# A change to a kernel

A Trainium2 kernel in raw Bass. Each change is traced through the code before it is run; then its result is given, and at the end why.

## The reference

~~~python
import numpy as np
import jax
import jax.numpy as jnp
def _softmax(x, axis=-1):
    return jax.nn.softmax(x, axis=axis)
def _gelu(x):
    return jax.nn.gelu(x, approximate=True)
def _silu(x):
    return jax.nn.silu(x)
def _sigmoid(x):
    return jax.nn.sigmoid(x)
def _layernorm(x, axis=-1, eps=1e-05):
    m = jnp.mean(x, axis=axis, keepdims=True)
    v = jnp.var(x, axis=axis, keepdims=True)
    return (x - m) / jnp.sqrt(v + eps)
def _scatter_add(tgt, idx, src, axis=0):
    return tgt.at[idx].add(src)
def _segment_sum(src, seg, n):
    return jax.ops.segment_sum(src, seg, n)
kernel_name = 'mk_gnn_ffn_d1_gnn_r32_0053bd'
def setup_inputs(seed: int=0):
    np.random.seed(seed)
    _w = jnp.asarray
    def _rec_inputs():
        import jax
        import jax.numpy as jnp
        _gk = jax.random.key(seed)
        x = -6.415e-05 + 1 * jax.random.normal(jax.random.fold_in(_gk, 1), (625, 512), jnp.float32)
        src = jax.random.randint(jax.random.fold_in(_gk, 2), (20000,), 0, 625, jnp.int32)
        dst = jax.random.randint(jax.random.fold_in(_gk, 3), (20000,), 0, 625, jnp.int32)
        _o = jnp.argsort(dst, stable=True)
        src = src[_o]
        dst = dst[_o]
        edge_type_8 = jax.random.randint(jax.random.fold_in(_gk, 12), (20000,), 0, 8, jnp.int32)
        return (x, src, dst, edge_type_8)
    x, src, dst, edge_type_8 = _rec_inputs()
    def _L0_gnn_setup():
        import jax, jax.numpy as jnp
        import numpy as np
        N = 625
        E = 5000
        D = 512
        R = 8
        key = jax.random.key(seed)
        ks = jax.random.split(key, 8)
        inp = {'input': jax.random.normal(ks[0], (N, D), dtype=jnp.float32), 'heads': jax.random.randint(ks[1], (E,), 0, N), 'tails': jax.random.randint(ks[2], (E,), 0, N), 'rel': jax.random.randint(ks[3], (E,), 0, R), 'W_self': jax.random.normal(ks[4], (D, D), dtype=jnp.float32) * 0.03, 'b_self': jnp.zeros((D,), dtype=jnp.float32), 'W_rel': jax.random.normal(ks[5], (2 * R, D, D), dtype=jnp.float32) * 0.03, 'b_rel': jnp.zeros((2 * R, D), dtype=jnp.float32)}
        return inp
    _L0_gnn_all = _L0_gnn_setup()
    _L0_gnn_in = {k: v for k, v in _L0_gnn_all.items() if k in ('W_self', 'b_self', 'W_rel', 'b_rel')}
    del _L0_gnn_all
    def _L0_ffn_setup():
        import jax, jax.numpy as jnp
        import numpy as np
        TOP_K = 2
        key = jax.random.key(seed)
        ks = jax.random.split(key, 4)
        b, t, d, e, h = (2, 64, 512, 8, 1024)
        scale = 0.02
        return {'x': jax.random.normal(ks[0], (b, t, d), dtype=jnp.float32), 'router_w': jax.random.normal(ks[1], (e, d), dtype=jnp.float32) * scale, 'router_b': jnp.zeros((e,), dtype=jnp.float32), 'fc1_w': jax.random.normal(ks[2], (e, 2 * h, d), dtype=jnp.float32) * scale, 'fc1_b': jnp.zeros((e, 2 * h), dtype=jnp.float32), 'fc2_w': jax.random.normal(ks[3], (e, d, h), dtype=jnp.float32) * scale, 'fc2_b': jnp.zeros((e, d), dtype=jnp.float32)}
    _L0_ffn_all = _L0_ffn_setup()
    _L0_ffn_in = {k: v for k, v in _L0_ffn_all.items() if k in ('router_w', 'router_b', 'fc1_w', 'fc1_b', 'fc2_w', 'fc2_b')}
    del _L0_ffn_all
    return {'x': x, 'src': src, 'dst': dst, 'edge_type_8': edge_type_8, 'L0_gnn_W_self': _L0_gnn_in['W_self'], 'L0_gnn_b_self': _L0_gnn_in['b_self'], 'L0_gnn_W_rel': _L0_gnn_in['W_rel'], 'L0_gnn_b_rel': _L0_gnn_in['b_rel'], 'L0_ffn_router_w': _L0_ffn_in['router_w'], 'L0_ffn_router_b': _L0_ffn_in['router_b'], 'L0_ffn_fc1_w': _L0_ffn_in['fc1_w'], 'L0_ffn_fc1_b': _L0_ffn_in['fc1_b'], 'L0_ffn_fc2_w': _L0_ffn_in['fc2_w'], 'L0_ffn_fc2_b': _L0_ffn_in['fc2_b']}
def reference(x, src, dst, edge_type_8, L0_gnn_W_self, L0_gnn_b_self, L0_gnn_W_rel, L0_gnn_b_rel, L0_ffn_router_w, L0_ffn_router_b, L0_ffn_fc1_w, L0_ffn_fc1_b, L0_ffn_fc2_w, L0_ffn_fc2_b):
    import jax
    import jax.numpy as jnp
    def _L0_gnn_ref(input, heads, tails, rel, W_self, b_self, W_rel, b_rel):
        import jax, jax.numpy as jnp
        import numpy as np
        N = 625
        E = 5000
        D = 512
        R = 8
        h_self = input @ W_self.T + b_self
        H_all = jnp.einsum('rod,nd->rno', W_rel, input) + b_rel[:, None, :]
        msg_to_heads = H_all[rel, tails]
        msg_to_tails = H_all[rel + R, heads]
        agg = jax.ops.segment_sum(msg_to_heads, heads, num_segments=N) + jax.ops.segment_sum(msg_to_tails, tails, num_segments=N)
        return jax.nn.relu(h_self + agg)
    def _L0_ffn_ref(x, router_w, router_b, fc1_w, fc1_b, fc2_w, fc2_b):
        import jax, jax.numpy as jnp
        import numpy as np
        TOP_K = 2
        n_experts = router_w.shape[0]
        temp = 1.0
        logits = (jnp.einsum('btd,ed->bte', x, router_w) + router_b) / temp
        topk_val, topk_idx = jax.lax.top_k(logits, TOP_K)
        weights = jax.nn.softmax(topk_val, axis=-1)
        onehot = jax.nn.one_hot(topk_idx, n_experts, dtype=x.dtype)
        cw = jnp.einsum('btk,btke->bte', weights, onehot)
        h = jnp.einsum('btd,efd->btef', x, fc1_w) + fc1_b
        h1, h2 = jnp.split(h, 2, axis=-1)
        a = jax.nn.silu(h1) * h2
        y = jnp.einsum('bteh,edh->bted', a, fc2_w) + fc2_b
        out = jnp.einsum('bted,bte->btd', y, cw)
        return out
    x = x + _L0_gnn_ref(_layernorm(x, axis=-1), src, dst, edge_type_8, L0_gnn_W_self, L0_gnn_b_self, L0_gnn_W_rel, L0_gnn_b_rel)
    x = x + _L0_ffn_ref(_layernorm(x, axis=-1)[None], L0_ffn_router_w, L0_ffn_router_b, L0_ffn_fc1_w, L0_ffn_fc1_b, L0_ffn_fc2_w, L0_ffn_fc2_b)[0]
    return x
_drawn_inputs = setup_inputs
def setup_inputs(seed=0):
    import zlib
    import numpy as np
    out = dict(_drawn_inputs(seed))
    spreads = {'L0_gnn_b_self': (0.0, 0.448),
     'L0_gnn_b_rel': (0.0, 0.1),
     'L0_ffn_router_b': (0.0, 0.8),
     'L0_ffn_fc1_b': (0.0, 0.8),
     'L0_ffn_fc2_b': (0.0, 0.467)}
    factors = {'L0_ffn_router_w': 3.222, 'L0_ffn_fc1_w': 4.455, 'L0_ffn_fc2_w': 4.466}
    for name, (base, spread) in spreads.items():
        noise = np.random.default_rng([zlib.crc32(name.encode()), seed]).standard_normal(out[name].shape)
        drawn = base * np.exp(spread * noise) if base else spread * noise
        out[name] = jnp.asarray(drawn.astype(out[name].dtype))
    for name, factor in factors.items():
        out[name] = (out[name] * factor).astype(out[name].dtype)
    return out
~~~

## The kernel

This version passes the check below. Parts that the changes do not touch are left out, as marked.

~~~python
from contextlib import ExitStack
import concourse.bass as bass
from concourse import mybir
F32 = mybir.dt.float32
F16 = mybir.dt.float16
I32 = mybir.dt.int32
U32 = mybir.dt.uint32
ACT = mybir.ActivationFunctionType
ALU = mybir.AluOpType
AX_X = mybir.AxisListType.X
P = 128
NODES = 625
D = 512
KD = D // P
NT = (NODES + P - 1) // P
PADDED = NT * P
LAST = NODES - (NT - 1) * P
EDGES = 20000
RELS = 8
EXPERTS = 8
HID = 1024
KH = HID // P
EP = 125
EC = EDGES // EP
EDGE_CHUNKS = (EDGES + NT * (P - 1)) // P
COLS_PER_REL = EC // RELS
COLS_PER_TILE = COLS_PER_REL // NT
RING = 20
HALF = RING // 2
SEG = 2 * COLS_PER_REL
TAIL = EDGE_CHUNKS - 4 * SEG
assert TAIL == 1 and SEG == 2 * RING
CH = 1024
REL_CHUNKS = 2
GNN_CHUNKS = REL_CHUNKS * (2 * RELS + 1)
# ... lines 36 to 42 stand in the diff
SA = 16.0
LN_EPS = 1e-5
def build(nc, x, src, dst, rel, gnn_w, b_self, b_rel, router_w, router_b, ffn_w, fc1_b, fc2_b, out):
    with ExitStack() as ctx:
        def sb(name, shape, dt):
            return ctx.enter_context(nc.sbuf_tensor(name, shape, dt))
        def sem(name):
            return ctx.enter_context(nc.semaphore(name))
        x_sb = sb("x_sb", [P, NT, D], F32)
        xT_hi = sb("xT_hi", [P, KD, PADDED], F16)
        xT_lo = sb("xT_lo", [P, KD, PADDED], F16)
        w_raw = sb("w_raw", [P, RAW, CH], F32)
        w_hi = sb("w_hi", [P, SLOTS, CH], F16)
        w_lo = sb("w_lo", [P, SLOTS, CH], F16)
        def self_sb(t):
            return (w_hi[:, KH + t, :] if t < 4 else w_lo[:, KH, :]).bitcast(F32)
# ... lines 59 to 71 left out
        edge_in = edge_part(3, I32)
        edge_t = edge_part(2, I32)
        edge_l = edge_part(2, I32)
        tile_f = edge_part(2, F32)
        place = edge_part(2, F32)
        place_i = edge_part(2, I32)
        lo_i = edge_part(2, I32)
# ... lines 79 to 85 left out
        wset = ((w_hi, w_lo), (w_hi2, w_lo2))
        xr_hi = part(NT * D).rearrange("p (t n) -> p t n", t=NT)
        xr_lo = part(NT * D).rearrange("p (t n) -> p t n", t=NT)
# ... lines 89 to 95 left out
        acc = part(2 * NT * D).bitcast(F32).rearrange("p (t n) -> p t n", t=NT)
        y_sb = part(2 * D).bitcast(F32)
        cwT = part(2 * PADDED).bitcast(F32)[0:EXPERTS, :]
        in_pass = part(2 * NT * EXPERTS * NT).bitcast(F32)\
            .rearrange("p (c e t) -> p c e t", c=NT, e=EXPERTS)
        xn = sb("xn", [P, 2, D], F32)
        b_rel_sb = sb("b_rel_sb", [2 * RELS, D], F32)
        rel_hot = sb("rel_hot", [P, 2, EDGE_CHUNKS, RELS], F16)
        count = sb("count", [P, NT, 2 * RELS], F32)
        b_self_row = w_lo[:, KH + 1, :].bitcast(F32)
        ident = sb("ident", [P, P], F32)
# ... lines 107 to 110 left out
        before = sb("before", [P, P], F32)
# ... lines 112 to 119 left out
        pad_i = sb("pad_i", [P, 2, NT], I32)
# ... lines 121 to 127 left out
        bank_i = sb("bank_i", [1, 2, EDGE_CHUNKS + 3], I32)
        code_i = sb("code_i", [P, EDGE_CHUNKS], I32)
        part_i = sb("part_i", [P, 2, EDGE_CHUNKS], I32)
# ... lines 131 to 148 left out
        pos = sb("pos", [P, NT, EXPERTS], F32)
        cw_a = sb("cw_a", [P, NT, EXPERTS], F32)
        cw = sb("cw", [P, NT, EXPERTS], F32)
        np_f = sb("np_f", [P, EXPERTS], F32)
# ... lines 153 to 160 stand in the diff
        b1_s = sb("b1_s", [P, EXPERTS * 2 * KH], F32)
        b2 = sb("b2", [EXPERTS, D], F32)
        ps = ctx.enter_context(nc.psum_tensor("ps", [P, 8, 512], F32))
        ps_flat = ps[:, :, :].rearrange("p b n -> p (b n)")
        rows_dram = nc.dram_tensor("rows_dram", [2 * RELS * PADDED, 2 * D], F16, kind="Internal").ap()
        y_dram = nc.dram_tensor("y_dram", [(PASSES + NT - 1) * P, D], F32, kind="Internal").ap()
# ... lines 167 to 171 left out
        s_raw = [sem(f"w_raw_loaded{s}") for s in range(RAW)]
        s_const = sem("consts_ready")
        s_pool = sem("pool_chain")
# ... lines 175 to 177 left out
        s_xn = sem("xn_ready")
        s_xT = sem("xn_transposed")
        s_xhi = sem("xT_hi_ready")
# ... lines 181 to 186 stand in the diff
        s_hot = sem("sort_hot_ready")
        s_sorted = sem("column_sorted")
        s_dec = sem("list_decoded")
# ... lines 190 to 208 left out
        s_cw = sem("cw_ready")
        s_cwt = sem("cw_transposed")
        s_cwc = sem("cwT_copied")
        s_b2 = sem("bias2_summed")
        s_acc = sem("acc_started")
# ... lines 214 to 216 left out
        s_xrh = sem("xr_hi_ready")
        s_xrl = sem("xr_lo_ready")
# ... lines 219 to 228 left out
        s_y = sem("y_ready")
        s_yst = sem("y_stored")
        s_yfree = sem("y_free")
# ... lines 232 to 240 left out
        def pairs(eng, expert):
            with eng.Fori(0, EXPERTS // 2 - 1) as i:
                expert(2 * i, 0, False)
                expert(2 * i + 1, 1, False)
# ... lines 245 to 260 stand in the diff
                sp.dma_start(edge_in[0:EP, n, :], a.rearrange("(p c) -> p c", c=EC)).then_inc(s_edges, 16)
            sp.dma_start(x_sb[:, 0:NT - 1, :],
                         x[0:(NT - 1) * P, :].rearrange("(t p) d -> p t d", p=P)).then_inc(s_x, 16)
            sp.wait_ge(s_xpad, 1)
            sp.dma_start(x_sb[0:LAST - 1, NT - 1, :], x[(NT - 1) * P:NODES - 1, :]).then_inc(s_x, 16)
            sp.dma_start(x_sb[LAST - 1:LAST, NT - 1, :], x[NODES - 1:NODES, :]).then_inc(s_x, 16)
            def load_gnn(chunk, slot):
                sp.dma_start(w_raw[:, slot, :], gnn_w[bass.ds(chunk, 1), :, :].rearrange("a p c -> p (a c)"))\
                    .then_inc(s_raw[slot], 16)
            load_gnn(0, 0)
            load_gnn(1, 1)
            sp.dma_start(b_rel_sb[:, :], b_rel).then_inc(s_brel, 16)
            sp.wait_ge(s_const, 4)
            for n in range(2):
                sp.dma_start(y_dram[0:PASSES * P, :].rearrange("(t p) c -> p t c", p=P)[:, :, n * D // 2:(n + 1) * D // 2],
                             zeros[:, :].bitcast(F32).rearrange("p (a c) -> p a c", a=1)
                             .to_broadcast([P, PASSES, D // 2])).then_inc(s_yzero, 16)
            sp.dma_start(b_self_row[:, :], b_self.to_broadcast([P, D])).then_inc(s_small, 16)
            sp.dma_start(rw_raw[:, :], router_w).then_inc(s_small, 16)
            sp.dma_start(rb_row[:, :], router_b.to_broadcast([P, EXPERTS])).then_inc(s_small, 16)
            sp.dma_start(b1[:, :], fc1_b).then_inc(s_small, 16)
            sp.dma_start(b2[:, :], fc2_b).then_inc(s_small, 16)
            def relation(r, q):
                sp.wait_ge(s_wlo, 2 * r + 2)
                load_gnn(2 * r + 2, 2 * (1 - q))
                load_gnn(2 * r + 3, 2 * (1 - q) + 1)
                sp.wait_ge(s_rlo, NT * (r + 1))
                sp.dma_start(rows_by_rel[:, bass.ds(r, 1), :, :].rearrange("p r t c -> p (r t) c"),
                             rows_out[:, q, :, :]).then_inc(s_store[q], 16)
# ... lines 290 to 301 stand in the diff
                    sp.dma_start(out[t * P:(t + 1) * P, :], acc[:, t, :]).then_inc(s_out, 16)
                else:
                    sp.dma_start(out[t * P:NODES - 1, :], acc[0:LAST - 1, t, :]).then_inc(s_out, 16)
                    sp.dma_start(out[NODES - 1:NODES, :], acc[LAST - 1:LAST, t, :]).then_inc(s_out, 16)
            sp.wait_ge(s_store[0], 16 * RELS)
            sp.wait_ge(s_store[1], 16 * RELS)
            sp.wait_ge(s_out, 16 * (NT + 1))
        @block.gpsimd
        def _(pool):
            links = [0]
            def link(ins):
                links[0] += 1
                ins.then_inc(s_pool, 1)
                pool.wait_ge(s_pool, links[0])
            link(pool.memset(ident[:, :], 0.0))
            pool.affine_select(out=ident[:, :], in_=ident[:, :], compare_op=ALU.not_equal, fill=1.0, base=0,
# ... lines 318 to 329 left out
            def gather(l, slot):
                pool.indirect_dma_start(gathered[:, slot, :], None, rows_dram[0:(l + 1) * RELS * PADDED, :],
                                        bass.IndirectOffsetOnAxis(ap=ring_idx[:, slot:slot + 1], axis=0))\
                    .then_inc(s_gat[slot], 16)
            def gather_half(l, a, h, batch, summed):
                if summed is not None:
                    pool.wait_ge(s_seg, summed)
                    pool.sem_inc(s_idx, 1)
                at = l * EDGE_CHUNKS + RING * a + HALF * h
                pool.tensor_copy(ring_idx[:, HALF * h:HALF * h + HALF],
                                 row_idx[:, :, :].rearrange("p l c -> p (l c)")[:, bass.ds(at, HALF)])\
                    .then_inc(s_idx, 1)
                pool.wait_ge(s_idx, batch)
                pool.sem_inc(s_pool, 1)
# ... lines 344 to 346 left out
            for l in range(2):
# ... lines 348 to 354 left out
                first = base + 2 * (1 + l)
                with pool.Fori(1, turns) as a:
                    for h in range(2):
                        gather_half(l, a, h, 4 * a + (first - 4 + 2 * (h + 1)),
                                    RING * a + (l * EDGE_CHUNKS - RING + HALF * (h + 1)))
                if l == 1:
                    pool.wait_ge(s_seg, EDGE_CHUNKS)
                pool.tensor_copy(ring_idx[:, RING:RING + 1],
# ... lines 363 to 380 stand in the diff
                        pool.wait_ge(s_done, 1)
                    pool.indirect_dma_start(w_raw[:, t % RAW, n * D:(n + 1) * D], None, y_dram[0:PASSES * P, :],
                                            bass.IndirectOffsetOnAxis(ap=y_idx[:, n, t:t + 1], axis=0))\
                        .then_inc(s_ygat[t], 16)
        @block.scalar
        def _(act):
            def split_hi(slot, raw, loaded, to=w_hi):
                act.wait_ge(s_raw[raw], loaded)
                act.activation(to[:, slot, :], w_raw[:, raw, :], ACT.Copy, scale=SW).then_inc(s_whi, 1)
            def layer_norm_part(n):
                act.wait_ge(s_var, n + 1)
                act.activation(std[:, :], rstd[:, :], ACT.Sqrt).then_inc(s_std, 1)
                for t in range(NT):
                    act.wait_ge(s_xT, NT * n + t + 1)
                    act.activation(xT_hi[:, :, t * P:(t + 1) * P],
                                   ps[:, 5 + t % 2, :].rearrange("p (k m) -> p k m", k=KD),
                                   ACT.Copy, scale=SX).then_inc(s_xhi, 1)
                    if n == 1:
                        act.activation(xr_hi[:, t, :], xn[:, t % 2, :], ACT.Copy, scale=SX).then_inc(s_xrh, 1)
# ... lines 400 to 403 left out
            act.activation(rw_hi[:, :], rw_raw[:, :], ACT.Copy, scale=SW).then_inc(s_rwh, 1)
            def relation(r, q, i):
                for t in range(NT):
                    if t >= NT - 2:
                        slot = 2 * (1 - q) + t - (NT - 2)
                        if t == NT - 2 and not (isinstance(r, int) and r == 0):
# ... lines 410 to 412 left out
                    if t == 0 and not (isinstance(i, int) and i == 0):
                        act.wait_ge(s_store[q], 16 * i)
                    act.activation(rows_out[:, q, t, 0:D], ps[:, 5 + (q + t) % 2, :], ACT.Copy,
                                   scale=SH / (SX * SW)).then_inc(s_rhi, 1)
            relation(0, 0, 0)
            relation(1, 1, 0)
            with act.Fori(1, RELS) as i:
                relation(2 * i, 0, i)
                relation(2 * i + 1, 1, i)
            for t in range(NT):
                act.wait_ge(s_tr, 2 * RELS * NT + t + 1)
                act.activation(self_sb(t), ps[:, 5 + t % 2, :], ACT.Copy, scale=1.0 / (SX * SW))\
                    .then_inc(s_self, 1)
            def split_ffn(e, n, parity):
                used = GNN_CHUNKS // RAW + (1 if n % RAW < GNN_CHUNKS % RAW else 0)
                split_hi(n, n % RAW, 48 * e + 16 * (n // RAW + used + 1), wset[parity][0])
            for j in range(KH):
                split_ffn(0, j, 0)
            layer_norm_part(1)
            for j in range(KH, SLOTS):
                split_ffn(0, j, 0)
# ... lines 434 to 436 left out
            act.sem_inc(s_y, 1)
            def expert(e, parity, last):
                def one(e, c, q, main):
                    split = main and not last
# ... lines 441 to 448 stand in the diff
                        for j in range(4 * g, 4 * g + 4):
                            act.activation(silu[:, j, :], ps[:, 2 + 2 * g, (j % 4) * P:(j % 4 + 1) * P], ACT.Silu,
                                           bias=b1[:, bass.ds(2 * KH * e + j, 1)], scale=1.0 / (SX * SW))\
                                .then_inc(s_silu, 1)
# ... lines 453 to 460 stand in the diff
                passes(act, mybir.EngineType.Activation, e, one)
            pairs(act, expert)
        @block.vector
        def _(dve):
# ... lines 465 to 469 left out
            def split_lo(slot, raw, hi_count, hi=w_hi, lo=w_lo):
                dve.wait_ge(s_whi, hi_count)
                dve.scalar_tensor_tensor(out=lo[:, slot, :], in0=w_raw[:, raw, :], scalar=SW,
                                         in1=hi[:, slot, :], op0=ALU.mult, op1=ALU.subtract)\
                    .then_inc(s_wlo, 1)
            def layer_norm_part(n):
                for t in range(NT):
# ... lines 477 to 479 left out
                    ins = dve.bn_stats(stats[:, t, :], x_sb[:, t, :])
# ... lines 481 to 484 left out
                dve.tensor_scalar(rstd[:, :], mv[:, :, 1], LN_EPS, None, ALU.add).then_inc(s_var, 1)
                dve.wait_ge(s_std, n + 1)
                link(dve.reciprocal(rstd[:, :], std[:, :]))
                def normalise(t):
                    if t >= 2:
                        dve.wait_ge(s_xT, NT * n + t - 1)
                        if n == 1:
                            dve.wait_ge(s_xrl, t - 1)
                    dve.tensor_scalar(xn[:, t % 2, :], x_sb[:, t, :], mv[:, t, 0:1], rstd[:, t:t + 1],
                                      ALU.subtract, ALU.mult).then_inc(s_xn, 1)
                def low(t):
                    dve.wait_ge(s_xhi, NT * n + t + 1)
                    dve.scalar_tensor_tensor(
                        out=xT_lo[:, :, t * P:(t + 1) * P],
                        in0=ps[:, 5 + t % 2, :].rearrange("p (k m) -> p k m", k=KD), scalar=SX,
                        in1=xT_hi[:, :, t * P:(t + 1) * P], op0=ALU.mult, op1=ALU.subtract)\
                        .then_inc(s_xlo, 1)
                    if n == 1:
                        dve.wait_ge(s_xrh, t + 1)
                        dve.scalar_tensor_tensor(out=xr_lo[:, t, :], in0=xn[:, t % 2, :], scalar=SX,
                                                 in1=xr_hi[:, t, :], op0=ALU.mult, op1=ALU.subtract)\
                            .then_inc(s_xrl, 1)
                for t in range(NT):
                    normalise(t)
                    if t >= 1:
                        low(t - 1)
                low(NT - 1)
            dve.memset(x_sb[96:P, NT - 1, :], 0.0).then_inc(s_xpad, 1)
            layer_norm_part(0)
            split_lo(0, 0, 1)
            split_lo(1, 1, 2)
# ... lines 516 to 525 left out
            link(dve.tensor_scalar(rel_f[E, :], rel_f[E, :], 256.0, 1.0, ALU.mult, ALU.add))
            for l in range(2):
                dve.tensor_tensor(packed[E, l, :, 1], place[E, l, :], rel_f[E, :], ALU.add)
# ... lines 529 to 532 left out
            for l in range(2):
                for b in range(NT):
                    ins = dve.tensor_tensor_scan(running[E, l, b, :], ones[E, :], in_bucket[E, l, b, :], 0.0,
                                                 ALU.mult, ALU.add)
# ... lines 537 to 541 left out
            link(dve.tensor_scalar(pad_f[:, :, :], total, float(P - 1), None, ALU.add))
# ... lines 543 to 545 left out
            for l in range(2):
                ins = dve.tensor_tensor_scan(pad_end[:, l, :], ones[:, 0:NT], pad_f[:, l, :], 0.0, ALU.mult, ALU.add)
# ... lines 548 to 588 left out
            def relation(r, q, first, second):
                for t in range(NT):
# ... lines 591 to 601 left out
                    dve.scalar_tensor_tensor(out=rows_out[:, q, t, D:2 * D], in0=ps[:, 5 + (q + t) % 2, :],
                                             scalar=SH / (SX * SW), in1=rows_out[:, q, t, 0:D],
                                             op0=ALU.mult, op1=ALU.subtract).then_inc(s_rlo, 1)
# ... lines 605 to 627 left out
            with dve.Fori(half + 1, RELS) as i:
# ... lines 629 to 634 left out
            for j in range(KH):
                split_lo(j, j % RAW, GNN_CHUNKS + j + 1)
            dve.wait_ge(s_rwh, 1)
            dve.scalar_tensor_tensor(out=rw_lo[:, :], in0=rw_raw[:, :], scalar=SW, in1=rw_hi[:, :],
                                     op0=ALU.mult, op1=ALU.subtract).then_inc(s_rwl, 1)
            dve.tensor_scalar(b1_s[:, :], b1[:, :], SX * SW, None, ALU.mult)
            dve.wait_ge(s_self, NT)
            for t in range(NT):
                ins = dve.tensor_tensor(self_sb(t), self_sb(t), b_self_row[:, :], ALU.add)
            link(ins)
            with dve.Fori(0, 4) as i:
# ... lines 646 to 650 left out
            dve.tensor_scalar(count[:, :, :], ps[:, 7, COUNTS:COUNTS + 2 * RELS * NT].rearrange(
                "p (t r) -> p t r", t=NT), SH, None, ALU.mult).then_inc(s_cnt, 1)
# ... lines 653 to 656 left out
            for t in range(NT):
                ins = dve.scalar_tensor_tensor(out=self_sb(t), in0=ps[:, t, :], scalar=1.0 / SH,
                                               in1=self_sb(t), op0=ALU.mult, op1=ALU.add)
            link(ins)
            for t in range(NT):
                ins = dve.scalar_tensor_tensor(out=x_sb[:, t, :], in0=self_sb(t), scalar=0.0,
# ... lines 663 to 670 stand in the diff
                                               scalar=1.0 / (SX * SW), in1=rb_row[:, :],
                                               op0=ALU.mult, op1=ALU.add)
            link(ins)
# ... lines 674 to 678 left out
            dve.tensor_tensor(soft[:, 0, :], top[:, :, 1], top[:, :, 0], ALU.subtract).then_inc(s_dif, 1)
            link(ins)
            link(dve.tensor_copy(top_if[:, :, :], top_i[:, :, :]))
            for e in range(EXPERTS):
                dve.scalar_tensor_tensor(out=hot1[:, :, e], in0=top_if[:, :, 0], scalar=float(e),
                                         in1=valid[:, :], op0=ALU.is_equal, op1=ALU.mult)
                ins = dve.scalar_tensor_tensor(out=hot2[:, :, e], in0=top_if[:, :, 1], scalar=float(e),
                                               in1=valid[:, :], op0=ALU.is_equal, op1=ALU.mult)
            link(ins)
            link(dve.tensor_tensor(mask[:, :, :], hot1[:, :, :], hot2[:, :, :], ALU.add))
            link(dve.tensor_copy(cum[:, 0, :], mask[:, 0, :]))
            for t in range(1, NT):
                link(dve.tensor_tensor(cum[:, t, :], cum[:, t - 1, :], mask[:, t, :], ALU.add))
            dve.sem_inc(s_cum, 1)
            dve.wait_ge(s_exp, 1)
            link(dve.tensor_scalar(soft[:, 0, :], soft[:, 1, :], 1.0, None, ALU.add))
            link(dve.reciprocal(soft[:, 2, :], soft[:, 0, :]))
            link(dve.tensor_tensor(soft[:, 3, :], soft[:, 1, :], soft[:, 2, :], ALU.mult))
# ... lines 697 to 700 left out
            dve.tensor_tensor(cw_a[:, :, :], hot1[:, :, :], by_tile(soft[:, 2, :]), ALU.mult)
            link(dve.tensor_tensor(cw[:, :, :], hot2[:, :, :], by_tile(soft[:, 3, :]), ALU.mult))
            dve.tensor_tensor(cw[:, :, :], cw[:, :, :], cw_a[:, :, :], ALU.add).then_inc(s_cw, 1)
# ... lines 704 to 706 left out
            link(dve.tensor_scalar(np_f[:, :], total, float(P - 1), None, ALU.add))
            link(dve.tensor_copy(np_i[:, :], np_f[:, :]))
            link(dve.tensor_scalar(np_i[:, :], np_i[:, :], 7, None, ALU.logical_shift_right))
# ... lines 710 to 718 stand in the diff
                                          op0=ALU.add, op1=ALU.mult))
            for c in range(NT):
                ins = dve.tensor_scalar(in_pass[:, c, :, :], cum[:, :, :].rearrange("p t e -> p e t"),
                                        -1.0 - P * c, None, ALU.add)
            link(ins)
            dve.sem_inc(s_plan, 1)
            def rows_of_tokens():
                link(dve.tensor_scalar(np_f[:, :], first_f[:, :], float(P), None, ALU.mult))
                link(dve.tensor_tensor(pos[:, :, :], pos[:, :, :], by_expert(np_f[:, :]), ALU.add))
                link(dve.tensor_tensor(hot1[:, :, :], hot1[:, :, :], pos[:, :, :], ALU.mult))
                link(dve.tensor_tensor(hot2[:, :, :], hot2[:, :, :], pos[:, :, :], ALU.mult))
                dve.tensor_reduce(y_row[:, 0, :], hot1[:, :, :], AX_X, ALU.add)
                link(dve.tensor_reduce(y_row[:, 1, :], hot2[:, :, :], AX_X, ALU.add))
                link(dve.tensor_copy(y_idx[:, :, :], y_row[:, :, :]))
            def expert(e, parity, last):
                def one(e, c, q, main):
                    split = main and not last
                    dve.wait_ge(s_disp, q + 1)
                    for t in range(NT):
                        at = NT * EXPERTS * c + NT * e + t
                        ins = dve.tensor_scalar(
                            slot_hot[:, t, :], iota_h[:, 0:P],
                            in_pass[:, :, :, :].rearrange("p c e t -> p (c e t)")[:, bass.ds(at, 1)], None,
                            ALU.is_equal)
                    ins.then_inc(s_slot, 1)
# ... lines 744 to 751 stand in the diff
                            ins = dve.scalar_tensor_tensor(
                                out=glu[:, j, :], in0=ps[:, 3 + 2 * g, (j % 4) * P:(j % 4 + 1) * P],
                                scalar=b1_s[:, bass.ds(2 * KH * e + KH + j, 1)], in1=silu[:, j, :],
                                op0=ALU.add, op1=ALU.mult)
                        ins.then_inc(s_glu, 1)
                        dve.wait_ge(s_ahi, 2 * q + g + 1)
# ... lines 758 to 777 stand in the diff
                                                   scalar=soft[:, 2 + n, t:t + 1], in1=acc[:, t, :],
                                                   op0=ALU.mult, op1=ALU.add)
                    if n == 0:
# ... lines 781 to 784 left out
        def _(pe):
            def product(to, lhs, rhs, terms, skip=False):
                n = 0
                for k in terms:
                    (lh, ll), (rh, rl) = lhs(k), rhs(k)
                    for a, b in ((lh, rh), (lh, rl), (ll, rh)):
                        ins = pe.matmul(to, a, b, start=(n == 0), stop=(n == 3 * len(terms) - 1))
                        n += 1
                return ins
            def layer_norm_part(n):
                for t in range(NT):
# ... lines 796 to 798 left out
                    for k in range(KD):
                        ins = pe.transpose(ps[:, 5 + t % 2, k * P:(k + 1) * P], xn[:, t % 2, k * P:(k + 1) * P],
                                           ident[:, :])
# ... lines 802 to 810 left out
            def sum_chunk(slot, hot, of, n_gathered, n_hot):
# ... lines 812 to 814 left out
                for part_at in range(2):
                    pe.matmul(ps_flat[:, bass.ds(tile * D, D)], dest_hot[:, hot, :],
# ... lines 817 to 821 left out
            def tiles_of(l, j, n):
                _, tiles = nc.values_load_multi_w_load_instructions(
                    bank_i[0:1, l, bass.ds(j, n)], engines=[mybir.EngineType.PE], min_val=0, max_val=NT - 1)
                return [(l, j + u, tile) for u, tile in enumerate(tiles)]
            def relation(r, q, first, second, i=None):
                for t in range(NT):
                    if t == 0:
                        pe.wait_ge(s_wlo, 2 * r + 2)
# ... lines 830 to 867 left out
            pe.wait_ge(s_wlo, GNN_CHUNKS)
# ... lines 869 to 879 left out
            with pe.Fori(0, 4) as i:
                for g in range(0, SEG, 4):
                    for s, of in enumerate(tiles_of(1, SEG * i + g, 4), g):
# ... lines 883 to 887 left out
            for t in range(NT):
                to = ps[0:2 * RELS, 5, t * P:(t + 1) * P] if t < 4 else ps[0:2 * RELS, 6, 0:P]
                ins = pe.transpose(to, count[:, t, :], ident[:, :])
# ... lines 891 to 906 left out
                              range(KD))
            ins.then_inc(s_lg, 1)
            pe.wait_ge(s_cum, 1)
# ... lines 910 to 931 stand in the diff
                    pe.wait_ge(s_slot, q + 1)
                    for n, rows in enumerate((xr_hi, xr_lo)):
                        for k in range(KD):
                            for t in range(NT):
                                ins = pe.matmul(ps[:, n, k * P:(k + 1) * P], rows[:, t, k * P:(k + 1) * P],
                                                slot_hot[:, t, :], start=(t == 0), stop=(t == NT - 1))
                    ins.then_inc(s_disp, 1)
                    pe.wait_ge(s_xgh, q + 1)
# ... lines 940 to 946 stand in the diff
                                lambda k: tuple(w[:, j, (2 * k + half_at) * P:(2 * k + half_at + 1) * P]
                                                for w in (wh, wl)),
                                lambda k: (xg_hi[:, k, :], xg_lo[:, k, :]), range(KD))
                        if j % 4 == 3:
                            ins.then_inc(s_fc1, 1)
                    pe.wait_ge(s_y, q + 1)
                    for k in range(KH):
# ... lines 954 to 960 stand in the diff
                                            stop=(k == KH - 1 and n == 2))
                    ins.then_inc(s_fc2, 1)
                passes(pe, mybir.EngineType.PE, e, one)
# ... lines 964 to 969 stand in the diff
    import concourse.bacc as bacc
    from concourse.bass_utils import run_bass_kernel_spmd
    gnn = np.concatenate([np.asarray(L0_gnn_W_rel), np.asarray(L0_gnn_W_self)[None]])
    gnn = gnn.transpose(0, 2, 1).reshape(2 * RELS + 1, 2, 2, P, D).transpose(0, 1, 3, 2, 4)
    gnn = gnn.reshape(GNN_CHUNKS, P, CH)
    fc1 = np.asarray(L0_ffn_fc1_w).reshape(EXPERTS, 2, KH, P, KD, P).transpose(0, 2, 5, 4, 1, 3)
    fc1 = fc1.reshape(EXPERTS, KH, P, CH)
    fc2 = np.asarray(L0_ffn_fc2_w).transpose(0, 2, 1).reshape(EXPERTS, 4, 2, P, D).transpose(0, 1, 3, 2, 4)
    fc2 = fc2.reshape(EXPERTS, 4, P, CH)
    named = {
# ... lines 980 to 983 left out
        "ffn_w": np.concatenate([fc1, fc2], axis=1).reshape(EXPERTS * SLOTS, P, CH),
        "fc1_b": np.asarray(L0_ffn_fc1_b).reshape(EXPERTS * 2 * KH, P).transpose(1, 0),
# ... lines 986 to 989 left out
    for name, a in named.items():
        a = np.ascontiguousarray(a)
        arrays[f"in_{name}"] = a
        args.append(nc.dram_tensor(f"in_{name}", a.shape, mybir.dt.from_np(a.dtype), kind="ExternalInput").ap())
    args.append(nc.dram_tensor("out_x", (NODES, D), F32, kind="ExternalOutput").ap())
    build(nc, *args)
    return run_bass_kernel_spmd(nc, [arrays], core_ids=[0]).results[0]["out_x"]
~~~

## The check

Each version is built for the chip and then run in the instruction-level simulator with its race detector on. The run must end, and the outputs must be finite and agree with the reference within bounds. A version can fail by a data race, a semaphore race, a deadlock, NaN or inf, wrong values, a read of memory that it has not written, or a refusal by the build. The simulator fills memory that was never written with NaN and refuses most reads of bytes that still belong to an earlier tile.

## Change 1, to the kernel above

~~~diff
--- before.py
+++ after.py
@@ -36,7 +36,10 @@
 SLOTS = 12
 COUNTS = 400
 RAW = 4
+POOL_FIRST, POOL_CHUNKS = (8, 9, 10, 11), (2, 5, 8, 11)
+DVE_CHUNKS = tuple(n for n in range(SLOTS) if n not in POOL_CHUNKS)
 PASSES = (2 * NODES + EXPERTS * P) // P
+BIAS2_BANKS = (2, 3, 4, 5, 7)
 SX = 64.0
 SW = 64.0
 SH = 64.0
@@ -153,8 +156,7 @@
         np_i = sb("np_i", [P, EXPERTS], I32)
         end_f = sb("end_f", [P, EXPERTS], F32)
         first_f = sb("first_f", [P, EXPERTS], F32)
-        base_i = sb("base_i", [1, EXPERTS], I32)
-        count_i = sb("count_i", [1, EXPERTS], I32)
+        plan_i = sb("plan_i", [1, EXPERTS, 2], I32)
         y_row = sb("y_row", [P, 2, NT], F32)
         y_idx = sb("y_idx", [P, 2, NT], U32)
         b1 = sb("b1", [P, EXPERTS * 2 * KH], F32)
@@ -181,6 +183,8 @@
         s_xlo = sem("xT_lo_ready")
         s_whi = sem("w_hi_ready")
         s_wlo = sem("w_lo_ready")
+        s_wlop = sem("w_lo_ready_by_pool")
+        s_scaled = sem("w_raw_scaled_by_pool")
         s_sum = sem("part_sum_ready")
         s_pre = sem("prefix_done")
         s_bank = sem("bank_table_ready")
@@ -245,16 +249,17 @@
             expert(EXPERTS - 2, 0, False)
             expert(EXPERTS - 1, 1, True)
         def plan_of(kind, e):
-            (_, (first,)), (_, (count,)) = (nc.values_load_multi_w_load_instructions(
-                table[0:1, bass.ds(e, 1)], engines=[kind], min_val=low, max_val=high)
-                for table, low, high in ((base_i, 0, PASSES - 1), (count_i, 1, NT)))
+            _, (first, count) = nc.values_load_multi_w_load_instructions(
+                plan_i[0:1, bass.ds(e, 1), :].rearrange("p e n -> p (e n)"), engines=[kind],
+                min_val=0, max_val=PASSES - 1)
             return first, count
         def passes(eng, kind, e, do):
             first, count = plan_of(kind, e)
             do(e, 0, first, True)
-            with eng.Fori(1, NT) as c:
-                with eng.If(count > c):
-                    do(e, c, first + c, False)
+            with eng.If(count > 1):
+                with eng.Fori(1, NT) as c:
+                    with eng.If(count > c):
+                        do(e, c, first + c, False)
         @block.sync
         def _(sp):
             for n, a in enumerate((src, dst, rel)):
@@ -290,12 +295,28 @@
             with sp.Fori(0, RELS) as i:
                 relation(2 * i, 0)
                 relation(2 * i + 1, 1)
-            with sp.Fori(0, EXPERTS * SLOTS // RAW) as i:
-                for s in range(RAW):
-                    sp.wait_ge(s_wlo, GNN_CHUNKS - RAW + RAW * i + s + 1)
-                    sp.dma_start(w_raw[:, s, :],
-                                 ffn_w[bass.ds(RAW * i + s, 1), :, :].rearrange("a p c -> p (a c)"))\
-                        .then_inc(s_raw[s], 16)
+            def wait_split(e, n):
+                pools = POOL_FIRST if isinstance(e, int) and e == 0 else POOL_CHUNKS
+                if n in pools:
+                    sp.wait_ge(s_wlop, len(pools) * e + (pools.index(n) + 1))
+                else:
+                    at = sum(m not in pools for m in range(n))
+                    sp.wait_ge(s_wlo, KH * e + (GNN_CHUNKS + at + 1))
+            def load_expert(e):
+                for n in range(SLOTS):
+                    if n >= RAW:
+                        wait_split(e, n - RAW)
+                    elif isinstance(e, int) and e == 0:
+                        sp.wait_ge(s_wlo, GNN_CHUNKS)
+                    else:
+                        wait_split(e - 1, n - RAW + SLOTS)
+                    sp.dma_start(w_raw[:, n % RAW, :],
+                                 ffn_w[bass.ds(SLOTS * e + n, 1), :, :].rearrange("a p c -> p (a c)"))\
+                        .then_inc(s_raw[n % RAW], 16)
+            load_expert(0)
+            load_expert(1)
+            with sp.Fori(2, EXPERTS) as e:
+                load_expert(e)
             for t in range(NT):
                 sp.wait_ge(s_done, t + 1)
                 if t < NT - 1:
@@ -363,18 +384,33 @@
                                  row_idx[:, l, EDGE_CHUNKS - 1:EDGE_CHUNKS]).then_inc(s_idx, 1)
                 pool.wait_ge(s_idx, first + 4 * (turns - 1) + 1)
                 gather(l, RING)
+            def split_lo(e, n, at, parity):
+                hi, lo = wset[parity]
+                pool.wait_ge(s_whi, SLOTS * e + (GNN_CHUNKS + n + 1))
+                pool.sem_inc(s_pool, 1)
+                pool.tensor_scalar(w_raw[:, n % RAW, :], w_raw[:, n % RAW, :], SW, None, ALU.mult)\
+                    .then_inc(s_scaled, 1)
+                pool.wait_ge(s_scaled, len(POOL_CHUNKS) * e + (at + 1))
+                pool.tensor_tensor(lo[:, n, :], w_raw[:, n % RAW, :], hi[:, n, :], ALU.subtract)\
+                    .then_inc(s_wlop, 1)
+            for at, n in enumerate(POOL_FIRST):
+                split_lo(0, n, at, 0)
             pool.wait_ge(s_yzero, 32)
             pool.wait_ge(s_plan, 1)
             pool.sem_inc(s_yfree, 1)
-            def store(e, c, q, main):
-                pool.wait_ge(s_y, q + 2)
-                pool.sem_inc(s_pool, 1)
-                pool.dma_start(y_dram[bass.ds(q * P, P), :], y_sb).then_inc(s_yst, 16)
-                pool.wait_ge(s_yst, 16 * q + 16)
-                pool.sem_inc(s_yfree, 1)
-            with pool.Fori(0, EXPERTS) as e:
-                passes(pool, mybir.EngineType.Pool, e, store)
-            pool.wait_ge(s_wlo, GNN_CHUNKS + EXPERTS * SLOTS)
+            def expert(e, parity, last):
+                def one(e, c, q, main):
+                    for at, n in enumerate(POOL_CHUNKS if main and not last else ()):
+                        split_lo(e + 1, n, at, 1 - parity)
+                    pool.wait_ge(s_y, q + 2)
+                    pool.sem_inc(s_pool, 1)
+                    pool.dma_start(y_dram[bass.ds(q * P, P), :], y_sb).then_inc(s_yst, 16)
+                    pool.wait_ge(s_yst, 16 * q + 16)
+                    pool.sem_inc(s_yfree, 1)
+                passes(pool, mybir.EngineType.Pool, e, one)
+            pairs(pool, expert)
+            pool.wait_ge(s_wlo, GNN_CHUNKS + EXPERTS * KH)
+            pool.wait_ge(s_wlop, EXPERTS * len(POOL_CHUNKS))
             for t in range(NT):
                 for n in range(2):
                     if t == RAW and n == 0:
@@ -441,8 +477,8 @@
                     act.wait_ge(s_disp, q + 2)
                     act.activation(xg_hi[:, :, :], ps[:, 0, :].rearrange("p (k n) -> p k n", k=KD), ACT.Copy)\
                         .then_inc(s_xgh, 1)
-                    for g in range(2):
-                        for n in range(4 * g, 4 * g + 4 if split else 0):
+                    for g, chunks in enumerate((range(7), range(7, 11))):
+                        for n in chunks if split else ():
                             split_ffn(e + 1, n, 1 - parity)
                         act.wait_ge(s_fc1, 2 * q + g + 1)
                         act.sem_inc(s_turn, 1)
@@ -453,8 +489,8 @@
                         act.wait_ge(s_glu, 2 * q + g + 1)
                         act.activation(aT_hi[:, 4 * g:4 * g + 4, :], glu[:, 4 * g:4 * g + 4, :], ACT.Copy,
                                        scale=SA / (SX * SW)).then_inc(s_ahi, 1)
-                    for n in range(KH, SLOTS if split else 0):
-                        split_ffn(e + 1, n, 1 - parity)
+                    if split:
+                        split_ffn(e + 1, SLOTS - 1, 1 - parity)
                     act.wait_ge(s_yfree, q + 1)
                     act.wait_ge(s_fc2, q + 1)
                     act.activation(y_sb, ps[:, 6, :], ACT.Copy, scale=1.0 / (SA * SW)).then_inc(s_y, 1)
@@ -663,8 +699,6 @@
                                                in1=x_sb[:, t, :], op0=ALU.max, op1=ALU.add)
             link(ins)
             layer_norm_part(1)
-            for j in range(KH, SLOTS):
-                split_lo(j, j % RAW, GNN_CHUNKS + j + 1)
             dve.wait_ge(s_lg, 1)
             for t in range(NT):
                 ins = dve.scalar_tensor_tensor(out=logits[:, t, :], in0=ps[:, 7, t * EXPERTS:(t + 1) * EXPERTS],
@@ -710,9 +744,9 @@
             link(dve.tensor_copy(end_f[:, :], np_i[:, :]))
             link(dve.tensor_scalar(np_f[:, :], end_f[:, :], 1.0, None, ALU.max))
             link(dve.tensor_tensor_scan(end_f[:, :], ones[:, 0:EXPERTS], np_f[:, :], 0.0, ALU.mult, ALU.add))
-            dve.tensor_copy(count_i[:, :], np_f[0:1, :])
+            dve.tensor_copy(plan_i[:, :, 1], np_f[0:1, :])
             link(dve.tensor_tensor(first_f[:, :], end_f[:, :], np_f[:, :], ALU.subtract))
-            dve.tensor_copy(base_i[:, :], first_f[0:1, :])
+            dve.tensor_copy(plan_i[:, :, 0], first_f[0:1, :])
             link(dve.tensor_tensor(pos[:, :, :], cum[:, :, :], mask[:, :, :], ALU.subtract))
             link(dve.tensor_tensor(pos[:, :, :], pos[:, :, :], by_expert(early), ALU.add))
             link(dve.scalar_tensor_tensor(out=cum[:, :, :], in0=pos[:, :, :], scalar=1.0, in1=mask[:, :, :],
@@ -744,8 +778,8 @@
                     dve.wait_ge(s_disp, q + 2)
                     dve.tensor_copy(xg_lo[:, :, :], ps[:, 1, :].rearrange("p (k n) -> p k n", k=KD))\
                         .then_inc(s_xgl, 1)
-                    for g in range(2):
-                        for n in range(4 * g, 4 * g + 4 if split else 0):
+                    for g, chunks in enumerate((DVE_CHUNKS[:5], DVE_CHUNKS[5:])):
+                        for n in chunks if split else ():
                             split_next(e, n, parity)
                         for j in range(4 * g, 4 * g + 4):
                             dve.wait_ge(s_silu, KH * q + j + 1)
@@ -758,20 +792,19 @@
                         dve.scalar_tensor_tensor(out=aT_lo[:, 4 * g:4 * g + 4, :], in0=glu[:, 4 * g:4 * g + 4, :],
                                                  scalar=SA / (SX * SW), in1=aT_hi[:, 4 * g:4 * g + 4, :],
                                                  op0=ALU.mult, op1=ALU.subtract).then_inc(s_alo, 1)
-                    for n in range(KH, SLOTS if split else 0):
-                        split_next(e, n, parity)
                 passes(dve, mybir.EngineType.DVE, e, one)
             def split_next(e, n, parity):
                 split_lo(n, n % RAW, SLOTS * e + (GNN_CHUNKS + SLOTS + n + 1), *wset[1 - parity])
-            dve.wait_ge(s_cwt, 2)
-            dve.tensor_copy(cwT[:, 0:4 * P], ps[0:EXPERTS, 6, :])
-            dve.tensor_copy(cwT[:, 4 * P:], ps[0:EXPERTS, 7, 128:256]).then_inc(s_cwc, 1)
             rows_of_tokens()
+            pairs(dve, expert)
+            dve.wait_ge(s_cwt, 1)
+            dve.tensor_copy(cwT[:, 0:4 * P], ps[0:EXPERTS, 0, :])
+            dve.tensor_copy(cwT[:, 4 * P:], ps[0:EXPERTS, 1, 0:P]).then_inc(s_cwc, 1)
             for t in range(NT):
                 dve.wait_ge(s_b2, t + 1)
-                dve.tensor_tensor(acc[:, t, :], ps[:, 2 + t % 4, :], x_sb[:, t, :], ALU.add).then_inc(s_acc, 1)
-            pairs(dve, expert)
-            for t in range(NT):
+                dve.tensor_tensor(acc[:, t, :], ps[:, BIAS2_BANKS[t], :], x_sb[:, t, :], ALU.add).then_inc(s_acc, 1)
+            for t in range(NT):
+                dve.wait_ge(s_acc, t + 1)
                 dve.wait_ge(s_ygat[t], 32)
                 for n in range(2):
                     ins = dve.scalar_tensor_tensor(out=acc[:, t, :], in0=w_raw[:, t % RAW, n * D:(n + 1) * D],
@@ -910,22 +943,14 @@
             pe.matmul(ps[:, 7, 0:EXPERTS], before[:, :], cum[:, NT - 1, :], start=True, stop=True)
             pe.matmul(ps[:, 7, 16:16 + EXPERTS], ones[:, 0:P], cum[:, NT - 1, :], start=True, stop=True)\
                 .then_inc(s_epre, 1)
-            pe.wait_ge(s_cw, 1)
+            pe.wait_ge(s_xrl, NT)
             pe.wait_ge(s_plan, 1)
-            for t in range(NT):
-                to = ps[0:EXPERTS, 6, t * P:(t + 1) * P] if t < 4 else ps[0:EXPERTS, 7, 128:256]
-                ins = pe.transpose(to, cw[:, t, :], ident[:, :])
-                if t >= 3:
-                    ins.then_inc(s_cwt, 1)
-            pe.wait_ge(s_cwc, 1)
-            for t in range(NT):
-                if t == 4:
-                    pe.wait_ge(s_acc, 1)
-                pe.matmul(ps[:, 2 + t % 4, :], cwT[:, t * P:(t + 1) * P], b2[:, :], start=True, stop=True)\
-                    .then_inc(s_b2, 1)
-            pe.wait_ge(s_xrl, NT)
-            pe.wait_ge(s_acc, NT)
             pe.sem_inc(s_disp, 1)
+            def wait_split(e, n):
+                pe.wait_ge(s_wlo, KH * e + (GNN_CHUNKS + min(n + 1, KH)))
+                if n >= POOL_CHUNKS[0]:
+                    pe.wait_ge(s_wlop, len(POOL_CHUNKS) * e + max(sum(m <= n for m in POOL_CHUNKS),
+                                                                  sum(m <= n for m in POOL_FIRST)))
             def expert(e, parity):
                 wh, wl = wset[parity]
                 def one(e, c, q, main):
@@ -940,7 +965,7 @@
                     pe.wait_ge(s_xgl, q + 1)
                     for j in range(KH):
                         if main:
-                            pe.wait_ge(s_wlo, SLOTS * e + (GNN_CHUNKS + j + 1))
+                            wait_split(e, j)
                         for half_at in range(2):
                             ins = product(
                                 ps[:, 2 + 2 * (j // 4) + half_at, (j % 4) * P:(j % 4 + 1) * P],
@@ -954,7 +979,7 @@
                         if k % 4 == 0:
                             pe.wait_ge(s_alo, 2 * q + k // 4 + 1)
                         if main and k % 2 == 0:
-                            pe.wait_ge(s_wlo, SLOTS * e + (GNN_CHUNKS + KH + k // 2 + 1))
+                            wait_split(e, KH + k // 2)
                         w_h, w_l = (w[:, KH + k // 2, (k % 2) * D:(k % 2 + 1) * D] for w in (wh, wl))
                         for n, (a, b) in enumerate(((aT_hi, w_h), (aT_hi, w_l), (aT_lo, w_h))):
                             ins = pe.matmul(ps[:, 6, :], a[:, k, :], b, start=(k == 0 and n == 0),
@@ -964,6 +989,14 @@
             with pe.Fori(0, EXPERTS // 2) as i:
                 expert(2 * i, 0)
                 expert(2 * i + 1, 1)
+            pe.wait_ge(s_cw, 1)
+            for t in range(NT):
+                ins = pe.transpose(ps[0:EXPERTS, t // 4, (t % 4) * P:(t % 4 + 1) * P], cw[:, t, :], ident[:, :])
+            ins.then_inc(s_cwt, 1)
+            pe.wait_ge(s_cwc, 1)
+            for t in range(NT):
+                pe.matmul(ps[:, BIAS2_BANKS[t], :], cwT[:, t * P:(t + 1) * P], b2[:, :], start=True, stop=True)\
+                    .then_inc(s_b2, 1)
 def kernel(x, src, dst, edge_type_8, L0_gnn_W_self, L0_gnn_b_self, L0_gnn_W_rel, L0_gnn_b_rel,
            L0_ffn_router_w, L0_ffn_router_b, L0_ffn_fc1_w, L0_ffn_fc1_b, L0_ffn_fc2_w, L0_ffn_fc2_b):
     import numpy as np
~~~

### Trace

**Step 1. Inventory, in diff order.**
- Constants: `POOL_FIRST`, `POOL_CHUNKS`, `DVE_CHUNKS`, `BIAS2_BANKS`.
- `base_i` and `count_i` become `plan_i` [1,8,2].
- New semaphores `s_wlop` and `s_scaled`.
- `plan_of` loads two values at once; `passes` gains an outer `If(count > 1)`.
- SP: the FFN load loop becomes `load_expert` with `wait_split`.
- - Pool: `split_lo` scales `w_raw` in place and writes `w_lo`/`w_lo2`; it runs for expert 0 and in each main pass but that of the last expert.
- ACT: chunk order 0-6, 7-10, 11.
- DVE: chunks 8-11 of expert 0 dropped; order (0,1,3,4,6), (7,9,10); `cwT` and `acc` moved after the experts.
- PE: `cw` transposes and bias products moved to the end, in banks 0, 1 and 2,3,4,5,7; new `wait_split`.

**Step 2. Plan table.** Is the order of the pair right? DVE writes `plan_i[:, :, 1]` from `np_f` (count) and `plan_i[:, :, 0]` from `first_f`. The rearranged pair is [first, count], matching `_, (first, count)`. PASSES = (1250+1024)//128 = 17, so the bound 0..16 holds count (1..5) and first. Both copies precede linked DVE instructions, then `dve.sem_inc(s_plan, 1)`. PE and Pool show the `s_plan` wait; ACT's is in left-out lines, and the count and base tables needed it equally. The outer `If` skips only a loop whose bodies would all be skipped.

**Step 3. SP slot reuse.** GNN_CHUNKS = 34. In expert 0, chunks 0-3 wait `s_wlo` 34, so every GNN low split is done. Chunk 4 waits split 0: `s_wlo` 35. Chunk 11 waits split 7: 42. In expert 1, chunk 0 waits `wait_split(0, 8)`: `s_wlop` 1, and chunk 3 waits 4. Chunk 4 waits chunk 0 of expert 1: 8+34+1 = 43. Chunk 6 waits chunk 2: `s_wlop` 5. Chunk 7 waits chunk 3, at=2: 45. For symbolic e=2, chunk 0 waits chunk 8 of expert 1: 4+3 = 7, right because POOL_CHUNKS.index(8)=2. Chunk 1 waits chunk 9, at = 6 (0,1,3,4,6,7): 8+34+7 = 49, the seventh DVE split. DVE runs exactly 8 per expert and Pool 4, so the bases 8e and 4e agree.

**Step 4. Pool split data.** Is `w_raw` still being read when Pool scales it? Pool waits `s_whi` 12e+34+n+1. ACT splits in order 0..11, so that value means its chunk n is finished reading, and ACT had waited `s_raw`. `s_scaled` then orders the in-place write before `tensor_tensor`; first values 1..4, expert 1 values 5..8, expert 7 values 29..32. The next load of the slot waits `s_wlop`. Operands are SBUF only, legal for GpSimd. Multiplying by 64 in fp32 is exact, so the low half is unchanged. The added `s_pool` increments are followed by no printed `link` on Pool.

**Step 5. Aliases of expert 0.** `w_lo` slot 8 is `self_sb(4)` and slot 9 is `b_self_row`. Does Pool overwrite them early? Its wait for `s_whi` 43 needs ACT's chunk 8, after ACT's `layer_norm_part(1)`, which waits `s_var` 2. DVE raises that after `link(ins)` on the `x_sb` update, the last reader of `self_sb`. The order holds.

**Step 6. Overwriting weight sets.** In expert e, ACT writes set 1-parity after `s_disp` q+2. PE raises it on a dispatch matmul behind expert e-1's fc2 matmuls, and the Trainium skill's TensorE page says matmuls complete in program order. DVE and Pool inherit it through `s_whi`.

**Step 7. Cycle among ACT, DVE, Pool, SP.** Expert 0, main pass, splitting expert 1. ACT does 0-3; load 4 needs DVE 0, load 5 DVE 1, load 6 Pool 2. DVE reaches 0,1,3,4,6 before any glu, and Pool starts with 2; ACT then does silu for g=0. ACT 7 needs DVE 3, 8 DVE 4, 9 Pool 5, 10 DVE 6; all precede without fc1 g=1. Load 11 needs DVE 7, run before DVE's g=1 glu. ACT 11 follows its g=1 work, then Pool 11, then the store. ACT's y needs `s_yfree` q+1, raised by Pool's `sem_inc` before the experts for q = 0 and after the previous store for later q, not by this store. Later experts repeat this. Expert 7 has `last`, so nothing splits. No cycle appears.

**Step 8. PE weight waits.** Expert 0: chunk j waits 34+j+1, and chunk 2 also `s_wlop` 1, which only over-waits. Chunks 8,9,10,11 wait `s_wlop` 3,3,3,4, covering 1,2,3,4. Expert 1 chunk 2: `s_wlop` 5; chunk 5: 6; chunk 8: 7; chunk 11: 8. DVE chunk 10 waits 34+16, all eight. All come from the preceding main pass.

**Step 9. Removed waits before the experts.** PE lost `s_cwc` and `s_acc`. Who still reads PSUM? Banks 5 and 6 from the layer norm are covered by `s_xrl` NT, whose DVE instruction follows the bank read and a wait for ACT. Bank 7's `total` and `early` are consumed by linked instructions before `s_plan`. Banks 0-4 were read for `self_sb` and linked earlier. `w_hi2` writes also follow `s_slot`, which DVE raises after `rows_of_tokens`. `y_idx` is linked before DVE's expert splits, and Pool's final `s_wlo` 98 covers it.

**Step 10. Moved bias products.** Banks 0 and 1: PE's last pass waited `s_xgh` and `s_xgl`, so both readers finished. `s_cwt` 1 sits on the last of five in-order transposes; DVE copies 512+128 columns, the full 640. Banks 2-5: fc2 waited the last `s_alo`, which follows glu and, through `s_ahi`, silu. Bank 6, possibly being read by ACT for y, is not used. Bank 7 is free. Five distinct banks need no reuse wait, and DVE waits `s_b2` t+1 for each. The final sum waits `s_acc` t+1. `cw`, `b2`, `x_sb` and `ident` are separate allocations. The arena lines for `part` are left out; later use of `acc` shortens its life.

**Step 11. Tail.** Pool waits `s_wlop` 32 = 4+7·4 and `s_wlo` 34+64. Both are reached exactly, so gathering into `w_raw` is safe.

**Step 12. Weighing.** No fault was found. The riskiest new access is Pool's in-place scaling of `w_raw`, closed by the `s_whi` wait before it and `s_wlop` in `wait_split`. Residual doubt lies in the left-out lines and the nested conditional loop. The forecast is that the version should pass.

Verdict before the run: it passes the check (chance of passing: 83 in 100).

### Result

The version passed the check.

## Why change 1 passed

A near version gave wrong values:

~~~text
output 0 (625, 512): relative error 9.253e-01 (under 2e-2 is asked for); farthest at (568, 199): 6.845386505126953 for -32.36878204345703
~~~

From that version to this one:

~~~diff
--- before.py
+++ after.py
@@ -185,4 +185,5 @@
         s_wlo = sem("w_lo_ready")
         s_wlop = sem("w_lo_ready_by_pool")
+        s_scaled = sem("w_raw_scaled_by_pool")
         s_sum = sem("part_sum_ready")
         s_pre = sem("prefix_done")
@@ -384,14 +385,15 @@
                 pool.wait_ge(s_idx, first + 4 * (turns - 1) + 1)
                 gather(l, RING)
-            for t in range(NT):
-                pool.wait_ge(s_xrh, t + 1)
-                pool.tensor_tensor(xr_lo[:, t, :], xn[:, t % 2, :], xr_hi[:, t, :], ALU.subtract)\
-                    .then_inc(s_xrl, 1)
-            def split_lo(e, n, parity):
+            def split_lo(e, n, at, parity):
                 hi, lo = wset[parity]
                 pool.wait_ge(s_whi, SLOTS * e + (GNN_CHUNKS + n + 1))
-                pool.tensor_tensor(lo[:, n, :], w_raw[:, n % RAW, :], hi[:, n, :], ALU.subtract).then_inc(s_wlop, 1)
-            for n in POOL_FIRST:
-                split_lo(0, n, 0)
+                pool.sem_inc(s_pool, 1)
+                pool.tensor_scalar(w_raw[:, n % RAW, :], w_raw[:, n % RAW, :], SW, None, ALU.mult)\
+                    .then_inc(s_scaled, 1)
+                pool.wait_ge(s_scaled, len(POOL_CHUNKS) * e + (at + 1))
+                pool.tensor_tensor(lo[:, n, :], w_raw[:, n % RAW, :], hi[:, n, :], ALU.subtract)\
+                    .then_inc(s_wlop, 1)
+            for at, n in enumerate(POOL_FIRST):
+                split_lo(0, n, at, 0)
             pool.wait_ge(s_yzero, 32)
             pool.wait_ge(s_plan, 1)
@@ -399,6 +401,6 @@
             def expert(e, parity, last):
                 def one(e, c, q, main):
-                    for n in POOL_CHUNKS if main and not last else ():
-                        split_lo(e + 1, n, 1 - parity)
+                    for at, n in enumerate(POOL_CHUNKS if main and not last else ()):
+                        split_lo(e + 1, n, at, 1 - parity)
                     pool.wait_ge(s_y, q + 2)
                     pool.sem_inc(s_pool, 1)
@@ -534,4 +536,9 @@
                         in1=xT_hi[:, :, t * P:(t + 1) * P], op0=ALU.mult, op1=ALU.subtract)\
                         .then_inc(s_xlo, 1)
+                    if n == 1:
+                        dve.wait_ge(s_xrh, t + 1)
+                        dve.scalar_tensor_tensor(out=xr_lo[:, t, :], in0=xn[:, t % 2, :], scalar=SX,
+                                                 in1=xr_hi[:, t, :], op0=ALU.mult, op1=ALU.subtract)\
+                            .then_inc(s_xrl, 1)
                 for t in range(NT):
                     normalise(t)
~~~

The weakest place is the low-half split that moved to Pool. ACT writes the high half as `ACT.Copy, scale=SW`, so it is near 64w, and `product` adds high and low parts as halves of one scaled number. Pool's subtraction must therefore start from 64w. The line `pool.tensor_scalar(w_raw[:, n % RAW, :], w_raw[:, n % RAW, :], SW, None, ALU.mult)` supplies that. `s_whi` holds it back until ACT has read the chunk, and `pool.wait_ge(s_scaled, ...)` holds the subtraction until the scaling is done.

The near version subtracted unscaled `w_raw`, leaving about w − 64w = −63w where a rounding remainder belongs. It made the same omission for the dispatched rows: Pool computed `xn - xr_hi` where `xr_hi` is scaled by `SX`, giving about −63x. With both wrong, a Pool fc1 chunk sums to 4096 − 4032 − 4032 = −3968 times wx in place of 4096, and a DVE chunk to 64. Everything stays finite and ordered, which fits a pure value error of 9.253e-01. The message names no line, and the share of each omission was not run. The kernel before the change was protected by `scalar=SW` and `scalar=SX` inside DVE's `scalar_tensor_tensor`. The deciding rule, both halves on one scale, comes from the code.

On a chip. No chip run of this version is shown, and a pass in the simulator leaves that open.

The trace in hindsight. The forecast was right. Step 4 decided it: it orders the in-place multiply after ACT's read and before the subtraction, and notes that a factor of 64 leaves the low half unchanged. Recounted values agree: 43, 45 and 49 in step 3, 32 for `s_scaled` and `s_wlop`, 98 for the final `s_wlo`. Step 2 rested on left-out lines for ACT's `s_plan` wait, step 9 for the definitions of `total` and `early`, and step 10 for the arena behind `part`. The pass settles those doubts, and the nested conditional loop, for the simulator only.

To carry over. When a fused scale-and-subtract is split into separate instructions or moved to another engine, check that the subtraction still sees the scaled operand and that the scaling waits for every reader of the unscaled bytes.
